# A change to a kernel

A Trainium2 kernel in Tile. Each change is traced through the code before it is run; then its result is given, and at the end why.

## The inputs

The reference program's inputs, by name, type and shape:

~~~text
L0_attn_x: float32 [2, 2048, 256]
L0_attn_lambdas: float32 [6, 1, 1, 256]
L0_attn_k_A: float32 [256, 64]
L0_attn_k_B: float32 [64, 256]
L0_attn_g_A: float32 [256, 128]
L0_attn_g_B: float32 [128, 256]
L0_attn_w_A: float32 [256, 64]
L0_attn_w_B: float32 [64, 256]
L0_attn_w_miu: float32 [1, 1, 256]
L0_attn_a_A: float32 [256, 64]
L0_attn_a_B: float32 [64, 256]
L0_attn_a_time: float32 [1, 1, 256]
L0_attn_x_A: float32 [256, 192]
L0_attn_x_B: float32 [6, 32, 256]
L0_attn_x_miu: float32 [1, 1, 256]
L0_attn_x_time: float32 [4, 64]
L0_attn_gn_gamma: float32 [256]
L0_attn_gn_beta: float32 [256]
L0_attn_rW: float32 [256, 256]
L0_attn_kW: float32 [256, 256]
L0_attn_vW: float32 [256, 256]
L0_attn_oW: float32 [256, 256]
L0_ffn_wi: float32 [1024, 256]
L0_ffn_bi: float32 [1024]
L0_ffn_wo: float32 [256, 1024]
L0_ffn_bo: float32 [256]
L0_ffn_lora_A: float32 [8, 16, 256]
L0_ffn_lora_B: float32 [8, 1024, 16]
L0_ffn_gate_w: float32 [8, 256]
L0_ffn_gate_b: float32 [8]
~~~

## The kernel

This version passes the check below. Parts that the changes do not touch are left out, as marked.

~~~python
import math
from contextlib import ExitStack
import concourse.bass as bass
import concourse.tile as tile
from concourse import mybir
from concourse.masks import make_identity
from concourse._compat import with_exitstack
F32 = mybir.dt.float32
U8 = mybir.dt.uint8
AF = mybir.ActivationFunctionType
ALU = mybir.AluOpType
AX = mybir.AxisListType
P = 128
# ... lines 14 to 25 stand in the diff
def timemix_gated_by_lora_experts(ctx: ExitStack, tc: tile.TileContext, a: dict, out: bass.AP):
    nc = tc.nc
    PS = bass.MemoryType.PSUM
    const = ctx.enter_context(tc.tile_pool(name="const", bufs=1))
    wp = ctx.enter_context(tc.tile_pool(name="weights", bufs=1))
    hold = ctx.enter_context(tc.tile_pool(name="hold", bufs=1))
    sb2 = ctx.enter_context(tc.tile_pool(name="sb2", bufs=2))
# ... lines 33 to 54 stand in the diff
    nc.sync.dma_start(out=cvec, in_=a["cvec"].rearrange("(m p) j -> p m j", p=P))
    gateb = const.tile([P, E], F32, name="gateb")
    nc.sync.dma_start(out=gateb, in_=a["gate_b"].partition_broadcast(P))
    def weight(name, rows=P):
        src = a[name]
        k, n = src.shape[0] // rows, src.shape[1]
        t = wp.tile([rows, k, n], F32, name=f"w_{name}")
        nc.sync.dma_start(out=t, in_=src.rearrange("(k p) n -> p k n", p=rows))
        return t
    gwT = weight("gateT")
    xA = weight("x_A")
    xB = weight("x_B", 96)
    rWT = weight("rWT")
    wkA = weight("wkA")
    wkB = weight("wkB")
    kWT = weight("kWT")
    load_x(1)
    aA = weight("a_A")
    aB = weight("a_B", 64)
    vWT = weight("vWT")
    gA = weight("g_A")
    gB = weight("g_B")
    oWT = weight("oWT")
    lAT = weight("lAT")
    lBT = weight("lBT")
    wiT = weight("wiT")
    woT = weight("woT")
    biT = const.tile([P, DFF // P], F32, name="biT")
    nc.sync.dma_start(out=biT, in_=a["bi"].rearrange("(k p) -> p k", p=P), allow_slow_non_contiguous=True)
    gamma = const.tile([P, C], F32, name="gamma")
    nc.sync.dma_start(out=gamma, in_=a["gn_gamma"].partition_broadcast(P))
    beta = const.tile([P, C], F32, name="beta")
    nc.sync.dma_start(out=beta, in_=a["gn_beta"].partition_broadcast(P))
    bo2 = const.tile([P, C], F32, name="bo2")
    nc.sync.dma_start(out=bo2, in_=a["bo"].partition_broadcast(P))
# ... lines 90 to 116 stand in the diff
        d = len(ap.shape)
        if d == 2:
            return ap.rearrange("p (n w h) -> p n w h", w=2, h=h)[:, :, which, :]
        return ap.rearrange("p m (n w h) -> p m n w h", w=2, h=h)[:, :, :, which, :]
    xtsel = const.tile([P, 2, H], F32, name="xtsel")
    nc.gpsimd.memset(xtsel, 0.0)
    for c in range(2):
        for par in range(2):
            rows = slice(64 * par, 64 * par + 64)
            nc.vector.tensor_copy(xtsel[rows, c, 2 * c + par : 2 * c + par + 1],
                                  cvec[rows, c, CV["x_time"] : CV["x_time"] + 1])
# ... lines 128 to 150 stand in the diff
        st = sb1.tile([P, NK, 6], F32, tag="bst", name=f"bst{i}")
        mv = sb1.tile([P, NK, 2], F32, tag="bmv", name=f"bmv{i}")
        for k in range(NK):
            nc.vector.bn_stats(st[:, k, :], xt[:, k, :])
            nc.vector.bn_aggr(mv[:, k, :], st[:, k, :])
        rstd = sb1.tile([P, NK], F32, tag="rstd", name=f"rstd{i}")
        nc.vector.tensor_scalar(rstd, mv[:, :, 1], LN_EPS, None, ALU.add)
        nc.scalar.activation(rstd, rstd, AF.Sqrt)
        nc.vector.reciprocal(rstd, rstd)
        xn = t512("ta", f"xn{i}", 4)
        for k in range(NK):
            nc.vector.tensor_scalar(xn[:, k, :], xt[:, k, :], mv[:, k, 0:1], rstd[:, k : k + 1],
                                    ALU.subtract, ALU.mult)
        yield
        xTp = psf(f"xTp{i}").rearrange("p (c t) -> p c t", c=2)
# ... lines 166 to 181 stand in the diff
                                           ALU.mult, ALU.add)
        yield
        lgp = psf(f"lgp{i}")[:, : NK * E].rearrange("p (k e) -> p k e", e=E)
        for k in range(NK):
            for c in range(2):
                nc.tensor.matmul(lgp[:, k, :], xT[:, c, k * P : (k + 1) * P], gwT[:, c, :],
                                 start=(c == 0), stop=(c == 1))
        lg = sb1.tile([P, NK, E], F32, tag="lg", name=f"lg{i}")
        nc.vector.tensor_tensor(lg, lgp, gateb.unsqueeze(1).broadcast_to([P, NK, E]), ALU.add)
        yield
        mixp = psf(f"mixp{i}").rearrange("p (m t) -> p m t", m=2)
        for m in range(2):
            for c in range(2):
                nc.tensor.matmul(mixp[:96, m, :], xA[:, c, m * 96 : (m + 1) * 96], xm[:, c, :],
                                 start=(c == 0), stop=(c == 1))
        mix = sb1.tile([96, 2, SUP], F32, tag="mix", name=f"mix{i}")
        nc.scalar.activation(mix, mixp[:96], AF.Tanh)
        mx = sb1.tile([P, NK], F32, tag="mx", name=f"mx{i}")
        nc.vector.tensor_reduce(mx, lg, AX.X, ALU.max)
        for k in range(NK):
            nc.vector.tensor_scalar(lg[:, k, :], lg[:, k, :], mx[:, k : k + 1], LOG_TINY,
                                    ALU.subtract, ALU.max)
        ex = sb1.tile([P, NK, E], F32, tag="ex", name=f"ex{i}")
        nc.scalar.activation(ex, lg, AF.Exp)
        yield
        gt = sb1.tile([P, NK, E, E], F32, tag="gt", name=f"gt{i}")
        ge = sb1.tile([P, NK, E, E], F32, tag="ge", name=f"ge{i}")
        other = lg.unsqueeze(2).broadcast_to([P, NK, E, E])
        own = lg.unsqueeze(3).broadcast_to([P, NK, E, E])
        nc.vector.tensor_tensor(gt, other, own, ALU.is_gt)
        nc.vector.tensor_tensor(ge, other, own, ALU.is_ge)
        nc.vector.tensor_tensor(ge, ge, lower.unsqueeze(1).broadcast_to([P, NK, E, E]), ALU.mult)
        nc.vector.tensor_tensor(gt, gt, ge, ALU.max)
        rank = sb1.tile([P, NK, E], F32, tag="rank", name=f"rank{i}")
        nc.vector.tensor_reduce(rank, gt, AX.X, ALU.add)
        oh = q["oh"] = sb2.tile([P, NK, 2, E], F32, tag="oh", name=f"oh{i}")
        for s in range(2):
            nc.vector.tensor_scalar(oh[:, :, s, :], rank, float(s), None, ALU.is_equal)
        den = sb1.tile([P, NK], F32, tag="den", name=f"den{i}")
        nc.vector.tensor_reduce(den, ex, AX.X, ALU.add)
        nc.vector.reciprocal(den, den)
        nc.vector.scalar_tensor_tensor(ex, rank, 2.0, ex, ALU.is_lt, ALU.mult)
        vsum = q["vsum"] = sb2.tile([P, NK], F32, tag="vsum", name=f"vsum{i}")
        nc.vector.tensor_reduce(vsum, ex, AX.X, ALU.add)
        nc.vector.tensor_tensor(vsum, vsum, den, ALU.mult)
        yield
        def mixed(g):
            r0, m = 32 * (g % 3), g // 3
            mp = psf(f"miu{i}_{g}").rearrange("p (c t) -> p c t", c=2)
            for c in range(2):
                nc.tensor.matmul(mp[:, c, :], xB[r0 : r0 + 32, m, c * P : (c + 1) * P],
                                 mix[r0 : r0 + 32, m, :], start=True, stop=True)
            xd = t512("ta", f"xd{i}_{g}", 4)
            for c in range(2):
                nc.vector.scalar_tensor_tensor(xd[:, c, :], mp[:, c, :], cv("lam", c, g), dx[:, c, :],
                                               ALU.add, ALU.mult)
            nc.gpsimd.tensor_add(xd, xd, xT)
            return xd
        def project(w, src, name, extra=None):
            p = psf(name).rearrange("p (c t) -> p c t", c=2)
# ... lines 242 to 249 left out
        AR = q["AR"] = sb2.tile([P, 2, 516], F32, tag="AR", name=f"AR{i}", bufs=3)
        BK = q["BK"] = sb2.tile([P, 2, 2 * SUP], F32, tag="BK", name=f"BK{i}", bufs=3)
        rv = AR[:, 1, 1:513].rearrange("p (c t) -> p c t", c=2)
        av = AR[:, 0, 0:512].rearrange("p (c t) -> p c t", c=2)
        bv = BK[:, 0, :].rearrange("p (c t) -> p c t", c=2)
        kv = BK[:, 1, :].rearrange("p (c t) -> p c t", c=2)
# ... lines 256 to 259 left out
        wkp = psf(f"wkp{i}")[:, :SUP]
# ... lines 261 to 264 left out
        wk = sb1.tile([P, SUP], F32, tag="wk", name=f"wk{i}")
# ... lines 266 to 270 left out
        kraw = sb1.tile([P, 2, SUP], F32, tag="kraw", name=f"kraw{i}")
        nc.scalar.copy(kraw, kp)
        ksq = t512("ta", f"ksq{i}", 4)
        nc.gpsimd.tensor_mul(ksq, kraw, kraw)
        yield
        nc.scalar.copy(rv, project(rWT, xr, f"rp{i}"))
        yield
        zp = psf(f"zp{i}").rearrange("p (c t) -> p c t", c=2)
        for co in range(2):
            nc.tensor.matmul(zp[:, co, :], wkB[0:64, 0, co * P : (co + 1) * P], wk[0:64, :], start=True, stop=True)
        dec = q["dec"] = sb2.tile([P, 2 * SUP], F32, tag="dec", name=f"dec{i}")
        dec3 = dec.rearrange("p (c t) -> p c t", c=2)
        for co in range(2):
            nc.scalar.activation(dec3[:, co, :], zp[:, co, :], AF.Sigmoid, bias=cv("w_miu", co))
        nc.vector.tensor_scalar(dec, dec, 2.0**-114, math.exp(-0.5), ALU.max, ALU.mult)
        yield
        ssp = psf(f"ssp{i}")[:, :SUP]
        for c in range(2):
            nc.tensor.matmul(ssp, ones, ksq[:, c, :], start=(c == 0), stop=(c == 1))
        rn = sb1.tile([P, SUP], F32, tag="rn", name=f"rn{i}")
        nc.vector.tensor_scalar(rn, ssp, 1e-24, None, ALU.max)
        nc.vector.reciprocal(rn, rn)
        yield
        xa = mixed(4)
        yield
        aap = psf(f"aap{i}")[:64, :SUP]
        for c in range(2):
            nc.tensor.matmul(aap, aA[:, c, :], xa[:, c, :], start=(c == 0), stop=(c == 1))
        aa = sb1.tile([64, SUP], F32, tag="aa", name=f"aa{i}")
        nc.scalar.copy(aa, aap)
        yield
        xg = mixed(5)
        yield
        agp = psf(f"agp{i}").rearrange("p (c t) -> p c t", c=2)
        for co in range(2):
            nc.tensor.matmul(agp[:, co, :], aB[:, 0, co * P : (co + 1) * P], aa, start=True, stop=True)
        ag = sb1.tile([P, 2, SUP], F32, tag="ag", name=f"ag{i}")
        for co in range(2):
            nc.scalar.activation(ag[:, co, :], agp[:, co, :], AF.Sigmoid, bias=cv("a_time", co))
        yield
        ggp = psf(f"ggp{i}")[:, :SUP]
        for c in range(2):
            nc.tensor.matmul(ggp, gA[:, c, :], xg[:, c, :], start=(c == 0), stop=(c == 1))
        gg = q["gg"] = sb2.tile([P, SUP], F32, tag="gg", name=f"gg{i}", bufs=3)
        nc.scalar.activation(gg, ggp, AF.Tanh)
        yield
        xv = mixed(3)
        yield
        vp = psf(f"vp{i}").rearrange("p (k c) -> p k c", k=NK)
        for k in range(NK):
            for c in range(2):
                nc.tensor.matmul(vp[:, k, :], xv[:, c, k * P : (k + 1) * P], vWT[:, c, :],
                                 start=(c == 0), stop=(c == 1))
        V = q["V"] = sb2.tile([P, NK, C], F32, tag="V", name=f"V{i}", bufs=3)
        nc.scalar.copy(V, vp)
        nc.scalar.activation(rn, rn, AF.Sqrt)
        sq = t512("ta", f"sq{i}", 4)
        nc.scalar.activation(sq, dec3, AF.Sqrt)
        yield
        kn = t512("ta", f"kn{i}", 4)
        nc.gpsimd.tensor_mul(kn, kraw, rn.unsqueeze(1).broadcast_to([P, 2, SUP]))
        nc.scalar.mul(av, kn, -1.0)
        nc.vector.scalar_tensor_tensor(bv, ag, 2.0, kn, ALU.mult, ALU.mult)
# ... lines 334 to 344 stand in the diff
            for c in range(2):
                nc.tensor.matmul(bop[:, k, :], rk[:, c, k * P : (k + 1) * P], xtsel[:, c, :],
                                 start=(c == 0), stop=(c == 1))
        bon = q["bon"] = sb2.tile([P, NK * H], F32, tag="bon", name=f"bon{i}", bufs=3)
        nc.vector.tensor_copy(bon, bop.rearrange("p k h -> p (k h)"))
        yield
# ... lines 351 to 381 stand in the diff
            first = bpv[:, :, 0:1].unsqueeze(1).broadcast_to([P, 2, np_, h])
            second = bpv[:, :, 1:2].unsqueeze(1).broadcast_to([P, 2, np_, h])
            qa = runs(AR[:, :, 0 : 2 * SUP], h, 1)
# ... lines 385 to 519 stand in the diff
        nc.vector.tensor_tensor(heads(Y), heads(Y), per_head(gmean), ALU.subtract)
        ysq = t512("tc", f"ysq{i}")
        nc.scalar.activation(ysq, Y, AF.Square)
        yield
        gvar = sb1.tile([P, KH], F32, tag="gvar", name=f"gvar{i}")
        nc.vector.tensor_reduce(gvar, heads(ysq), AX.X, ALU.add)
        nc.vector.tensor_scalar(gvar, gvar, 1.0 / HS, GN_EPS, ALU.mult, ALU.add)
        nc.scalar.activation(gvar, gvar, AF.Sqrt)
        nc.vector.reciprocal(gvar, gvar)
        nc.vector.tensor_tensor(heads(Y), heads(Y), per_head(gvar), ALU.mult)
        nc.gpsimd.tensor_mul(Y, Y, gamma.unsqueeze(1).broadcast_to([P, NK, C]))
        nc.gpsimd.tensor_add(Y, Y, beta.unsqueeze(1).broadcast_to([P, NK, C]))
        bonv = t512("tc", f"bonv{i}")
        nc.gpsimd.tensor_mul(heads(bonv), heads(V), per_head(q["bon"]))
        nc.gpsimd.tensor_add(Y, Y, bonv)
        yield
        yield
        gp = psf(f"gp{i}").rearrange("p (k c) -> p k c", k=NK)
        for k in range(NK):
            nc.tensor.matmul(gp[:, k, :], q["gg"][:, k * P : (k + 1) * P], gB[:, 0, :], start=True, stop=True)
        nc.vector.tensor_tensor(Y, Y, gp, ALU.mult)
        yield
        ygp = psf(f"ygp{i}").rearrange("p (c t) -> p c t", c=2)
        for c in range(2):
            for k in range(NK):
                nc.tensor.transpose(ygp[:, c, k * P : (k + 1) * P], Y[:, k, c * P : (c + 1) * P], ident)
        yg = t512("tc", f"yg{i}")
        nc.scalar.copy(yg, ygp)
        yield
        op = psf(f"op{i}").rearrange("p (k c) -> p k c", k=NK)
        for k in range(NK):
            for c in range(2):
                nc.tensor.matmul(op[:, k, :], yg[:, c, k * P : (k + 1) * P], oWT[:, c, :],
                                 start=(c == 0), stop=(c == 1))
# ... lines 554 to 560 stand in the diff
        q = data[i]
        xT, oh, vsum = q["xT"], q["oh"], q["vsum"]
        lap = psf(f"lap{i}")[:, : NK * P].rearrange("p (k r) -> p k r", k=NK)
        for k in range(NK):
            for c in range(2):
                nc.tensor.matmul(lap[:, k, :], xT[:, c, k * P : (k + 1) * P], lAT[:, c, :],
                                 start=(c == 0), stop=(c == 1))
        la = t512("tf", f"la{i}").rearrange("p k (s r) -> p k s r", s=2)
        for k in range(NK):
            for s in range(2):
                nc.vector.tensor_tensor(
                    la[:, k, s, :].rearrange("p (e r) -> p e r", r=R),
                    lap[:, k, :].rearrange("p (e r) -> p e r", r=R),
                    oh[:, k, s, :].unsqueeze(2).broadcast_to([P, E, R]), ALU.mult)
        yield
        latp = psf(f"latp{i}").rearrange("p (s t) -> p s t", s=2)
        for s in range(2):
            for k in range(NK):
                nc.tensor.transpose(latp[:, s, k * P : (k + 1) * P], la[:, k, s, :], ident)
        lat = t512("tf", f"lat{i}")
        nc.scalar.copy(lat, latp)
        yield
        hT = sb1.tile([P, DFF // P, SUP], F32, tag="hT", name=f"hT{i}")
        for f in range(DFF // P):
            fc = slice(f * P, (f + 1) * P)
            basep = psf(f"basep{i}_{f}")[:, :SUP]
            for c in range(2):
                nc.tensor.matmul(basep, wiT[:, c, fc], xT[:, c, :], start=(c == 0), stop=(c == 1))
            base = sb2.tile([P, SUP], F32, tag="base", name=f"base{i}_{f}")
            nc.scalar.activation(base, basep, AF.Identity, bias=biT[:, f : f + 1])
            yield
            lop = psf(f"lop{i}_{f}").rearrange("p (s t) -> p s t", s=2)
            nc.tensor.matmul(lop, lBT[:, 0, fc], lat, start=True, stop=True)
            hs = sb2.tile([P, 2, SUP], F32, tag="hs", name=f"hs{i}_{f}")
            nc.vector.tensor_tensor(hs, lop, base.unsqueeze(1).broadcast_to([P, 2, SUP]), ALU.add)
            nc.scalar.activation(hs, hs, AF.Relu)
            nc.gpsimd.tensor_add(hT[:, f, :], hs[:, 0, :], hs[:, 1, :])
            yield
        gate = q["gate"] = t512("gate", f"gate{i}")
        for k in range(NK):
            fop = psf(f"fop{i}_{k}")[:, :C]
            for f in range(DFF // P):
                nc.tensor.matmul(fop, hT[:, f, k * P : (k + 1) * P], woT[:, f, :],
                                 start=(f == 0), stop=(f == DFF // P - 1))
            nc.vector.tensor_tensor(gate[:, k, :], fop, bo2, ALU.add)
            yield
        sg = t512("tf", f"sg{i}")
        for k in range(NK):
            nc.scalar.activation(sg[:, k, :], gate[:, k, :], AF.Sigmoid, scale=vsum[:, k : k + 1])
# ... lines 610 to 619 stand in the diff
            if next(part[2], part) is part:
                live.remove(part)
def kernel(**inputs):
    import numpy as np
    import concourse.bacc as bacc
    from concourse.bass_utils import run_bass_kernel_spmd
    g = {k[3:]: np.asarray(v) for k, v in inputs.items()}
    at = {k[5:]: v for k, v in g.items() if k.startswith("attn_")}
    ff = {k[4:]: v for k, v in g.items() if k.startswith("ffn_")}
    flat = {
        "x": at["x"].reshape(B * T, C),
        "cvec": np.stack([*at["lambdas"].reshape(6, C), at["x_miu"].reshape(C), at["w_miu"].reshape(C),
                          at["a_time"].reshape(C), at["x_time"].reshape(C)], axis=1),
        "x_A": at["x_A"],
        "x_B": at["x_B"].reshape(192, C),
        "rWT": at["rW"].T, "kWT": at["kW"].T, "vWT": at["vW"].T, "oWT": at["oW"].T,
        "wkA": np.concatenate([at["w_A"], at["k_A"]], axis=1),
        "wkB": np.concatenate([at["w_B"], at["k_B"]], axis=0),
        "a_A": at["a_A"], "a_B": at["a_B"], "g_A": at["g_A"], "g_B": at["g_B"],
        "gn_gamma": at["gn_gamma"], "gn_beta": at["gn_beta"],
        "gateT": ff["gate_w"].T, "gate_b": ff["gate_b"],
        "lAT": ff["lora_A"].reshape(E * R, C).T,
        "lBT": ff["lora_B"].transpose(0, 2, 1).reshape(E * R, DFF),
        "wiT": ff["wi"].T, "bi": ff["bi"], "woT": ff["wo"].T, "bo": ff["bo"],
    }
    nc = bacc.Bacc("TRN2", target_bir_lowering=False, num_devices=1)
    arrays, args = {}, {}
    for name, v in flat.items():
        v = np.ascontiguousarray(v)
        arrays[f"in_{name}"] = v
        args[name] = nc.dram_tensor(f"in_{name}", v.shape, mybir.dt.from_np(v.dtype), kind="ExternalInput").ap()
    out = nc.dram_tensor("out_0", (B, T, C), F32, kind="ExternalOutput").ap()
    with tile.TileContext(nc) as tc:
        timemix_gated_by_lora_experts(tc, args, out)
    r = run_bass_kernel_spmd(nc, [arrays], core_ids=[0])
    return r.results[0]["out_0"]
~~~

## The check

Each version is built for the chip and then run in the instruction-level simulator with its race detector on. The run must end, and the outputs must be finite and agree with the reference within bounds. A version can fail by a data race, a semaphore race, a deadlock, NaN or inf, wrong values, a read of memory that it has not written, or a refusal by the build. The simulator fills memory that was never written with NaN and refuses most reads of bytes that still belong to an earlier tile. Tile gives a tile its slot at its first write; tiles of one tag take their slots in the order in which the code first writes them, while other ready work may be reordered; a deadlock over slots is found when the kernel is built.

## Change 1, to the kernel above

~~~diff
--- before.py
+++ after.py
@@ -14,12 +14,15 @@
 B, T, C = 2, 2048, 256
 H, HS = 4, 64
 DFF, E, R = 1024, 8, 16
+L = 64
 SUP = 256
-NK = SUP // P
-LEVELS = [1, 2, 4, 8, 16, 32, 64]
+NK = SUP // (B * L)
+NCH = SUP // L
+LEVELS = [1, 2, 4, 8, 16, 32]
+LMAX = LEVELS[-1]
 LN_EPS = 1e-5
 GN_EPS = 1e-5 * H
-DW = 132
+DW = 66
 LOG_TINY = -87.3365
 CV = {"lam": 0, "x_miu": 6, "w_miu": 7, "a_time": 8, "x_time": 9}
 @with_exitstack
@@ -33,22 +36,23 @@
     sb1 = ctx.enter_context(tc.tile_pool(name="sb1", bufs=1))
     ps_f = ctx.enter_context(tc.tile_pool(name="ps_f", bufs=2, space=PS))
     ps_lev = ctx.enter_context(tc.tile_pool(name="ps_lev", bufs=2, space=PS))
-    ps_inv = ctx.enter_context(tc.tile_pool(name="ps_inv", bufs=2, space=PS))
-    ps_ch = ctx.enter_context(tc.tile_pool(name="ps_ch", bufs=2, space=PS))
+    ps_inv = ctx.enter_context(tc.tile_pool(name="ps_inv", bufs=1, space=PS))
+    ps_ch = ctx.enter_context(tc.tile_pool(name="ps_ch", bufs=1, space=PS))
     def psf(name):
         return ps_f.tile([P, 512], F32, tag="f", name=name)
     def t512(tag, name, bufs=None):
         return sb2.tile([P, 2, SUP], F32, tag=tag, name=name, bufs=bufs)
-    xin = a["x"].rearrange("(b n k p) c -> b n p k c", b=B, k=NK, p=P)
-    xout = out.rearrange("b (n k p) c -> b n p k c", k=NK, p=P)
-    NSUP = T // SUP
-    blocks = [(b, n) for n in range(NSUP) for b in range(B)]
+    xin = a["x"].rearrange("(b n k p) c -> b n p k c", b=B, k=NK, p=L)
+    xout = out.rearrange("b (n k p) c -> b n p k c", k=NK, p=L)
+    NBLK = B * T // SUP
     xs_t = {}
+    def half(b):
+        return slice(L * b, L * b + L)
     def load_x(i):
-        if i < len(blocks) and i not in xs_t:
-            b, n = blocks[i]
+        if i < NBLK and i not in xs_t:
             t = sb2.tile([P, NK, C], F32, tag="x", name=f"x{i}", bufs=4)
-            nc.sync.dma_start(out=t, in_=xin[b, n])
+            for b in range(B):
+                nc.sync.dma_start(out=t[half(b)], in_=xin[b, i])
             xs_t[i] = t
     load_x(0)
     cvec = const.tile([P, 2, 10], F32, name="cvec")
@@ -90,27 +94,31 @@
     nc.vector.tensor_scalar(bo2, bo2, 2.0, None, ALU.mult)
     ident = const.tile([P, P], F32, name="ident")
     make_identity(nc, ident)
+    eye = const.tile([P, L], F32, name="eye")
+    for b in range(B):
+        nc.vector.tensor_copy(eye[half(b)], ident[half(b), half(b)])
     ones = const.tile([P, P], F32, name="ones")
     nc.gpsimd.memset(ones, 1.0)
     lower = const.tile([P, E, E], F32, name="lower")
     nc.gpsimd.memset(lower, 1.0)
     nc.gpsimd.affine_select(out=lower, in_=lower, compare_op=ALU.is_gt, fill=0.0, base=0,
                             pattern=[[1, E], [-1, E]], channel_multiplier=0)
-    mask = const.tile([P, len(LEVELS), 64], U8, name="mask")
-    maskT = const.tile([P, len(LEVELS), 64], U8, name="maskT")
+    mask = const.tile([P, len(LEVELS), LMAX], U8, name="mask")
+    maskT = const.tile([P, len(LEVELS), LMAX], U8, name="maskT")
     for m, second in ((mask, 0), (maskT, 1)):
-        mf = t512("ta", f"mf{second}", 4).rearrange("p a t -> p (a t)")[:, : len(LEVELS) * 64]
+        mf = t512("ta", f"mf{second}", 4).rearrange("p a t -> p (a t)")[:, : len(LEVELS) * LMAX]
         nc.gpsimd.memset(mf, 1.0)
         for li, h in enumerate(LEVELS):
-            n, lo = 64 // h, second * h
-            mv = mf[:, li * 64 : (li + 1) * 64].rearrange("p (n h) -> p n h", h=h)
-            nc.gpsimd.affine_select(out=mv, in_=mv, compare_op=ALU.is_ge, fill=0.0, base=-lo,
-                                    pattern=[[-2 * h, n], [0, h]], channel_multiplier=1)
-            nc.gpsimd.affine_select(out=mv, in_=mv, compare_op=ALU.is_ge, fill=0.0, base=lo + h - 1,
-                                    pattern=[[2 * h, n], [0, h]], channel_multiplier=-1)
-        nc.vector.tensor_copy(m, mf.rearrange("p (l c) -> p l c", c=64))
+            n, lo = LMAX // h, second * h
+            for b in range(B):
+                mv = mf[half(b), li * LMAX : (li + 1) * LMAX].rearrange("p (n h) -> p n h", h=h)
+                nc.gpsimd.affine_select(out=mv, in_=mv, compare_op=ALU.is_ge, fill=0.0, base=-lo,
+                                        pattern=[[-2 * h, n], [0, h]], channel_multiplier=1)
+                nc.gpsimd.affine_select(out=mv, in_=mv, compare_op=ALU.is_ge, fill=0.0, base=lo + h - 1,
+                                        pattern=[[2 * h, n], [0, h]], channel_multiplier=-1)
+        nc.vector.tensor_copy(m, mf.rearrange("p (l c) -> p l c", c=LMAX))
     def mask_of(m, li, h, k):
-        n = 64 // h
+        n = LMAX // h
         v = m[:, li, :].rearrange("p (n h) -> p n h", h=h)
         return v.unsqueeze(1).broadcast_to([P, k, n, h])
     def runs(ap, h, which):
@@ -128,23 +136,21 @@
     def cv(name, c, j=0):
         k = CV[name] + j
         return cvec[:, c, k : k + 1]
-    Dbuf = [hold.tile([P, 2, 8, DW], F32, name=f"D{j}") for j in range(4)]
-    M1buf = [hold.tile([P, 4, P], F32, name=f"M1_{j}") for j in range(2)]
-    RLbuf = [hold.tile([P, 2 * NK, 2], F32, name=f"RL{j}") for j in range(3)]
-    STbuf = [[hold.tile([P, 2, P], F32, name=f"ST{b}_{j}") for j in range(2)] for b in range(B)]
-    for t in Dbuf + M1buf + RLbuf + STbuf[0] + STbuf[1]:
+    Dbuf = [hold.tile([P, 2, 8 * NK, DW], F32, name=f"D{j}") for j in range(2)]
+    M1buf = [hold.tile([P, NK, H, L], F32, name=f"M1_{j}") for j in range(2)]
+    STbuf = [hold.tile([P, 2, B, L], F32, name=f"ST_{j}") for j in range(2)]
+    for t in Dbuf + M1buf + STbuf:
         nc.gpsimd.memset(t, 0.0)
-    xT_last = {}
+    first = hold.tile([P, 2, NCH, L], F32, name="first")
+    nc.gpsimd.memset(first, 0.0)
+    xT_last = [first]
     data = {}
-    state = [0] * B
-    count = {"D": 0, "M1": 0}
+    state = [0]
+    count = {"M1": 0}
     def take(bufs, kind):
         count[kind] += 1
         return bufs[count[kind] % len(bufs)]
-    def head_cols(pair, par):
-        return slice(pair * P + par * 64, pair * P + par * 64 + 64)
     def front(i):
-        b, n = blocks[i]
         q = data[i] = {}
         load_x(i + 1)
         xt = q["x"] = xs_t.pop(i)
@@ -166,16 +172,17 @@
         for c in range(2):
             for k in range(NK):
                 nc.tensor.transpose(xTp[:, c, k * P : (k + 1) * P], xn[:, k, c * P : (c + 1) * P], ident)
-        xTb = sb2.tile([P, 2, SUP + 1], F32, tag="xT", name=f"xT{i}", bufs=3)
-        if n == 0:
-            nc.vector.memset(xTb[:, :, 0:1], 0.0)
-        else:
-            nc.vector.tensor_copy(xTb[:, :, 0:1], xT_last[b][:, :, SUP : SUP + 1])
-        nc.scalar.copy(xTb[:, :, 1:], xTp)
-        xT_last[b] = xTb
-        xT = q["xT"] = xTb[:, :, 1:]
+        xT = q["xT"] = sb2.tile([P, 2, SUP], F32, tag="xT", name=f"xT{i}", bufs=3)
+        nc.scalar.copy(xT, xTp)
         dx = sb1.tile([P, 2, SUP], F32, tag="dx", name=f"dx{i}")
-        nc.gpsimd.tensor_sub(dx, xTb[:, :, 0:SUP], xT)
+        xj = xT.rearrange("p c (j t) -> p c j t", t=L)
+        dj = dx.rearrange("p c (j t) -> p c j t", t=L)
+        xm_, dm = xT.rearrange("p c (j t) -> p (c j) t", t=L), dx.rearrange("p c (j t) -> p (c j) t", t=L)
+        nc.gpsimd.tensor_sub(dm[:, :, 1:], xm_[:, :, 0 : L - 1], xm_[:, :, 1:])
+        nc.gpsimd.tensor_sub(dj[:, :, B:, 0:1], xj[:, :, 0 : NCH - B, L - 1 : L], xj[:, :, B:, 0:1])
+        before = xT_last[0]
+        nc.gpsimd.tensor_sub(dj[:, :, 0:B, 0:1], before[:, :, NCH - B :, L - 1 : L], xj[:, :, 0:B, 0:1])
+        xT_last[0] = xj
         xm = t512("ta", f"xm{i}", 4)
         for c in range(2):
             nc.vector.scalar_tensor_tensor(xm[:, c, :], dx[:, c, :], cv("x_miu", c), xT[:, c, :],
@@ -334,11 +341,6 @@
         nc.gpsimd.tensor_mul(kv, kn, sq)
         rk = t512("ta", f"rk{i}", 4)
         nc.gpsimd.tensor_mul(rk, kn, rv)
-        RL = q["RL"] = RLbuf[i % len(RLbuf)]
-        lastr = q["lastr"] = AR[:, 1, 1:513].rearrange("p (m t) -> p m t", t=P)[:, :, P - 1 : P]
-        for par in range(2):
-            rows = slice(64 * par, 64 * par + 64)
-            nc.vector.tensor_copy(RL[rows, :, par : par + 1], lastr[rows])
         yield
         bop = psf(f"bop{i}")[:, : NK * H].rearrange("p (k h) -> p k h", h=H)
         for k in range(NK):
@@ -351,31 +353,42 @@
     def levels(i):
         q = data[i]
         AR, BK = q["AR"], q["BK"]
-        Ds, Xs, Zs = [], [], []
-        for k in range(NK):
-            Ds.append(take(Dbuf, "D"))
-            Xs.append(sb2.tile([P, 4, P], F32, tag="X", name=f"X{i}_{k}", bufs=2))
-            Zs.append(sb2.tile([P, 4, P], F32, tag="Z", name=f"Z{i}_{k}", bufs=4))
-            for t in (Xs[k], Zs[k]):
-                nc.gpsimd.tensor_copy(t, ident.unsqueeze(1).broadcast_to([P, 4, P]))
-        q["D"], q["Z"] = Ds, Zs
+        D = q["D"] = Dbuf[i % 2]
+        X = sb1.tile([P, NK, H, L], F32, tag="X", name=f"X{i}")
+        Z = q["Z"] = sb2.tile([P, NK, H, L], F32, tag="Z", name=f"Z{i}")
+        nc.gpsimd.tensor_copy(X.rearrange("p k e t -> p (k e) t"),
+                              eye.unsqueeze(1).broadcast_to([P, NK * H, L]))
         bp = q["dec"]
-        def products(li, h, k):
-            D = Ds[k]
-            levp = [ps_lev.tile([P, 2, 2, P], F32, tag="lev", name=f"lev{i}_{k}_{h}_{par}") for par in range(2)]
-            for pair in range(2):
-                c0 = pair * SUP + k * P
-                for key in range(2):
-                    for par in range(2):
-                        rows = slice(64 * par, 64 * par + 64)
-                        nc.tensor.matmul(
-                            levp[par][:, pair, key, :].rearrange("p (q n h) -> p q n h", q=2, h=h),
-                            BK[rows, key, c0 : c0 + P], runs(AR[rows, :, c0 : c0 + P], h, 1),
-                            start=True, stop=True)
+        def products(li, h):
+            levp = [ps_lev.tile([P, 8 * NK, LMAX], F32, tag="lev", name=f"lev{i}_{h}_{par}") for par in range(2)]
+            out_ = [t.rearrange("p (m q) (n h) -> p m q n h", q=2, h=h) for t in levp]
+            for k in range(NK):
+                for pair in range(2):
+                    for key in range(2):
+                        for b in range(B):
+                            for par in range(2):
+                                rows, c0 = half(par), ((pair * NK + k) * B + b) * L
+                                nc.tensor.matmul(out_[par][half(b), (k * 2 + pair) * 2 + key],
+                                                 BK[rows, key, c0 : c0 + L],
+                                                 runs(AR[rows, :, c0 : c0 + L], h, 1), start=True, stop=True)
             for par in range(2):
                 nc.vector.copy_predicated(
-                    runs(D[:, par, :, 0:P], h, 1), mask_of(mask, li, h, 8),
-                    levp[par].rearrange("p a b (q n h) -> p (a b q) n h", q=2, h=h))
+                    runs(D[:, par, :, 0:L], h, 1), mask_of(mask, li, h, 8 * NK),
+                    levp[par].rearrange("p m (n h) -> p m n h", h=h))
+        def last_queries():
+            lp = [ps_lev.tile([P, 4 * NK, 1], F32, tag="lev", name=f"last{i}_{par}") for par in range(2)]
+            for k in range(NK):
+                for pair in range(2):
+                    for key in range(2):
+                        for b in range(B):
+                            for par in range(2):
+                                rows, c0 = half(par), ((pair * NK + k) * B + b) * L
+                                nc.tensor.matmul(lp[par][half(b), (k * 2 + pair) * 2 + key, :],
+                                                 BK[rows, key, c0 : c0 + L], AR[rows, 1, c0 + L : c0 + L + 1],
+                                                 start=True, stop=True)
+            for par in range(2):
+                nc.vector.tensor_copy(
+                    D[:, par].rearrange("p (m q) v -> p m q v", q=2)[:, :, 1, L : L + 1], lp[par])
         def decay_on(h, bp):
             np_ = SUP // h
             bpv = bp.rearrange("p (n w) -> p n w", w=2)
@@ -385,135 +398,166 @@
             nc.vector.tensor_tensor(qa, qa, first, ALU.mult)
             ka = runs(BK, h, 0)
             nc.gpsimd.tensor_mul(ka, ka, second)
-            nbp = sb2.tile([P, np_], F32, tag=f"bp{2 * h}", name=f"bp{i}_{2 * h}", bufs=3 if h == 64 else 1)
+            nbp = sb2.tile([P, np_], F32, tag=f"bp{2 * h}", name=f"bp{i}_{2 * h}", bufs=3 if h == LMAX else 1)
             nc.gpsimd.tensor_mul(nbp, bpv[:, :, 0], bpv[:, :, 1])
             return nbp
+        def each():
+            for e in range(H):
+                for k in range(NK):
+                    for b in range(B):
+                        yield e, k, b
+        def Nt(e, k, b):
+            return D[half(b), e % 2, (k * 2 + e // 2) * 4, 0:L]
+        def inv_tile(name):
+            t = ps_inv.tile([P, NK, 512], F32, tag="inv", name=name)
+            return (t[:, :, 0 : H * LMAX], t[:, 0, H * LMAX : (1 + NK) * H * LMAX].rearrange("p (k c) -> p k c", k=NK),
+                    t[:, :, 0 : H * L])
+        def by_head(t, h):
+            return t.rearrange("p k (e n h) -> p k e n h", e=H, h=h)
+        def flat(t, h, which):
+            return runs(t.rearrange("p k e t -> p (k e) t"), h, which)
+        def first_inverse():
+            m1 = by_head(inv_tile(f"n{i}")[0], 1)
+            for e, k, b in each():
+                nc.tensor.matmul(m1[half(b), k, e], Nt(e, k, b), runs(eye[half(b)], 1, 0), start=True, stop=True)
+            nc.vector.copy_predicated(flat(X, 1, 0).rearrange("p (k e) n h -> p k e (n h)", k=NK),
+                                      maskT[:, 0, :].unsqueeze(1).unsqueeze(1).broadcast_to([P, NK, H, LMAX]),
+                                      m1.rearrange("p k e n h -> p k e (n h)"))
+        def first_transpose():
+            zp = inv_tile(f"zt{i}")[2].rearrange("p k (e t) -> p k e t", t=L)
+            for e, k, b in each():
+                nc.tensor.matmul(zp[half(b ^ k), k, e], X[half(b), k, e, :], eye[half(b)], start=True, stop=True)
+            nc.scalar.copy(Z, zp)
         M1s = {}
-        def inverse1(li, h, k):
-            D, X, Z = Ds[k], Xs[k], Zs[k]
-            Nt = [D[:, par, 4 * pair, 0:P] for par in range(2) for pair in range(2)]
-            m1p = ps_inv.tile([P, 4, 64], F32, tag="inv", name=f"m1p{i}_{k}_{h}")
-            for hd in range(4):
-                nc.tensor.matmul(m1p[:, hd, :].rearrange("p (n h) -> p n h", h=h), Nt[hd],
-                                 runs(ident if h == 1 else X[:, hd, :], h, 0), start=True, stop=True)
-            m1v = m1p.rearrange("p m (n h) -> p m n h", h=h)
-            if h == 1:
-                nc.vector.copy_predicated(runs(X, h, 0), mask_of(maskT, li, h, 4), m1v)
-                Nall = D.rearrange("p a (b m) v -> p (a b) m v", m=4)[:, :, 0, 0:P]
-                nc.vector.copy_predicated(runs(Z, h, 1), mask_of(mask, li, h, 4), runs(Nall, h, 1))
-            else:
-                M1s[k] = take(M1buf, "M1")
-                nc.scalar.copy(runs(M1s[k], h, 0), m1v)
-        def inverse2(li, h, k):
-            M1, X, Z = M1s[k], Xs[k], Zs[k]
-            xz = ps_inv.tile([P, 2, 4, 64], F32, tag="inv", name=f"xz{i}_{k}_{h}")
-            for hd in range(4):
-                if h < 64:
-                    nc.tensor.matmul(xz[:, 0, hd, :].rearrange("p (n h) -> p n h", h=h), Z[:, hd, :],
-                                     runs(M1[:, hd, :], h, 0), start=True, stop=True)
-                nc.tensor.matmul(xz[:, 1, hd, :].rearrange("p (n h) -> p n h", h=h), M1[:, hd, :],
-                                 runs(Z[:, hd, :], h, 1), start=True, stop=True)
-            if h < 64:
-                nc.vector.copy_predicated(runs(X, h, 0), mask_of(maskT, li, h, 4),
-                                          xz[:, 0].rearrange("p m (n h) -> p m n h", h=h))
-            nc.vector.copy_predicated(runs(Z, h, 1), mask_of(mask, li, h, 4),
-                                      xz[:, 1].rearrange("p m (n h) -> p m n h", h=h))
+        def inverse1(li, h):
+            m1 = inv_tile(f"m1p{i}_{h}")[0]
+            m1h = by_head(m1, h)
+            for e, k, b in each():
+                nc.tensor.matmul(m1h[half(b ^ k), k, e], Nt(e, k, b), runs(X[half(b), k, e, :], h, 0),
+                                 start=True, stop=True)
+            M1 = M1s[0] = take(M1buf, "M1")
+            for k in range(NK):
+                nc.scalar.copy(runs(M1[:, k], h, 0), m1h[:, k])
+        def inverse2(li, h):
+            M1 = M1s[0]
+            xp, zp, _ = inv_tile(f"xz{i}_{h}")
+            xh, zh = by_head(xp, h), by_head(zp, h)
+            if h < LMAX:
+                for e, k, b in each():
+                    nc.tensor.matmul(xh[half(b), k, e], Z[half(b ^ k), k, e, :], runs(M1[half(b ^ k), k, e, :], h, 0),
+                                     start=True, stop=True)
+            for k in range(NK):
+                for e in range(H):
+                    for b in range(B):
+                        nc.tensor.matmul(zh[half(b), k, e], M1[half(b), k, e, :], runs(Z[half(b), k, e, :], h, 1),
+                                         start=True, stop=True)
+            for k in range(NK):
+                if h < LMAX:
+                    nc.vector.copy_predicated(runs(X[:, k], h, 0), mask_of(maskT, li, h, H), xh[:, k])
+                nc.vector.copy_predicated(runs(Z[:, k], h, 1), mask_of(mask, li, h, H), zh[:, k])
         todo = [None] + list(enumerate(LEVELS)) + [None]
         for now, before in zip(todo[1:], todo[:-1]):
             if now:
-                products(*now, 0)
-                yield
-                products(*now, 1)
+                products(*now)
                 bp = decay_on(now[1], bp)
-                if now[1] == 64:
-                    q["bp"] = bp
-                    nc.vector.tensor_tensor(q["lastr"], q["lastr"], bp.unsqueeze(2), ALU.mult)
                 yield
             if before:
-                for k in range(NK):
-                    inverse1(*before, k)
+                if before[1] == 1:
+                    first_inverse()
                     yield
-                if before[1] > 1:
-                    for k in range(NK):
-                        inverse2(*before, k)
-                        yield
+                    first_transpose()
+                    yield
+                else:
+                    inverse1(*before)
+                    yield
+                    inverse2(*before)
+                    yield
+        q["bp"] = bp
+        last_queries()
+        lastr = AR[:, 1, 1:513].rearrange("p (m t) -> p m t", t=L)[:, :, L - 1 : L]
+        nc.vector.tensor_tensor(lastr, lastr, bp.unsqueeze(2), ALU.mult)
+        yield
     def chunks(i):
-        b, n = blocks[i]
         q = data[i]
-        AR, BK, RL, V, bp, xt = q["AR"], q["BK"], q["RL"], q["V"], q["bp"], q["x"]
+        AR, BK, V, xt = q["AR"], q["BK"], q["V"], q["x"]
+        D, Z = q["D"], q["Z"]
+        bpk = q["bp"].rearrange("p (a k b) -> p a k b", a=2, k=NK)
         Y = sb1.tile([P, NK, C], F32, tag="Y", name=f"Y{i}")
-        for k in range(NK):
-            D, Z = q["D"][k], q["Z"][k]
-            D6 = D.rearrange("p a (b y q) v -> p a b y q v", b=2, y=2)
-            S = STbuf[b][state[b] % 2]
-            Sn = STbuf[b][(state[b] + 1) % 2]
-            state[b] += 1
-            chp = ps_ch.tile([P, 512], F32, tag="ch", name=f"rhsp{i}_{k}")
-            for pair in range(2):
-                c0 = pair * SUP + k * P
-                for key in range(2):
-                    j = 256 + (pair * 2 + key) * 2
-                    nc.tensor.matmul(chp[:, j : j + 2], BK[:, key, c0 : c0 + P], RL[:, pair * NK + k, :],
-                                     start=True, stop=True)
-                nc.tensor.matmul(chp[:, pair * P : (pair + 1) * P], AR[:, 0, c0 : c0 + P], S[:, pair, :],
-                                 start=True, stop=False)
-                for par in range(2):
-                    nc.tensor.matmul(chp[:, head_cols(pair, par)], D6[:, par, pair, 1, 0, 0:P],
-                                     V[:, k, head_cols(pair, par)], start=False, stop=(par == 1))
-            rhs = sb1.tile([P, C], F32, tag="rhs", name=f"rhs{i}_{k}")
-            nc.scalar.copy(rhs, chp[:, :C])
-            for par in range(2):
-                nc.vector.tensor_copy(
-                    D6[:, par, :, :, 1, P : P + 1],
-                    chp[:, 256:264].rearrange("p (a y r) -> p a y r", a=2, y=2)[:, :, :, par : par + 1])
-            yield
+        YS = t512("tc", f"YS{i}")
+        def of_head(ap, e):
+            return ap[:, e * L : (e + 1) * L]
+        def pair_matrix(k, b, par, pair, key, query):
+            return D[half(b), par, ((k * 2 + pair) * 2 + key) * 2 + query, query : query + L]
+        def ch_tile(name):
+            return ps_ch.tile([P, 2, 512], F32, tag="ch", name=name)[:, :, 0:P].rearrange("p z (a j) -> p z a j", a=2)
+        for k in range(NK):
+            S = STbuf[state[0] % 2]
+            Sn = STbuf[(state[0] + 1) % 2]
+            state[0] += 1
+            Sd = sb1.tile([P, 2, B, L], F32, tag="Sd", name=f"Sd{i}_{k}")
+            nc.gpsimd.tensor_mul(Sd, S, bpk[:, :, k, :].unsqueeze(3).broadcast_to([P, 2, B, L]))
+            def carried(dst, query, flip):
+                for pair in range(2):
+                    for b in range(B):
+                        for par in range(2):
+                            c0 = ((pair * NK + k) * B + b) * L + query
+                            nc.tensor.matmul(dst[half(b ^ flip), par, pair, :], AR[half(par), query, c0 : c0 + L],
+                                             S[half(par), pair, b, :], start=True, stop=True)
+            rvp = psf(f"rvp{i}_{k}")[:, 0:C]
+            for e in range(H):
+                for b in range(B):
+                    nc.tensor.matmul(of_head(rvp[half(b ^ k)], e), pair_matrix(k, b, e % 2, e // 2, 1, 0),
+                                     of_head(V[half(b), k, :], e), start=True, stop=True)
+            RV = sb1.tile([P, C], F32, tag="RV", name=f"RV{i}_{k}")
+            nc.scalar.copy(RV, rvp)
             BTp = psf(f"BTp{i}_{k}").rearrange("p (a y s) -> p a y s", a=2, y=2)
             for pair in range(2):
-                c0 = pair * SUP + k * P
+                c0 = (pair * NK + k) * B * L
                 for key in range(2):
                     nc.tensor.transpose(BTp[:, pair, key, :], BK[:, key, c0 : c0 + P], ident)
             BT = sb1.tile([P, 2, 2, P], F32, tag="BT", name=f"BT{i}_{k}")
             nc.scalar.copy(BT, BTp)
             yield
-            up = ps_ch.tile([P, 512], F32, tag="ch", name=f"up{i}_{k}")
+            rp = ch_tile(f"rhsp{i}_{k}")
+            carried(rp, 0, k)
+            rhs = sb1.tile([P, C], F32, tag="rhs", name=f"rhs{i}_{k}")
+            nc.vector.tensor_tensor(rhs.rearrange("p (a z j) -> p z a j", a=2, z=2), rp,
+                                    RV.rearrange("p (a z j) -> p z a j", a=2, z=2), ALU.add)
+            yield
+            up = ps_ch.tile([P, 2, 512], F32, tag="ch", name=f"up{i}_{k}")[:, 0, 0:C]
+            for e in range(H):
+                for b in range(B):
+                    nc.tensor.matmul(of_head(up[half(b)], e), Z[half(b ^ k), k, e, :], of_head(rhs[half(b ^ k)], e),
+                                     start=True, stop=True)
+            U = sb1.tile([P, C], F32, tag="U", name=f"U{i}_{k}")
+            nc.scalar.copy(U, up)
+            yield
+            sp = ch_tile(f"sp{i}_{k}")
             for pair in range(2):
-                for par in range(2):
-                    nc.tensor.matmul(up[:, head_cols(pair, par)], Z[:, 2 * par + pair, :],
-                                     rhs[:, head_cols(pair, par)], start=True, stop=True)
-            U = sb1.tile([P, C], F32, tag="U", name=f"U{i}_{k}")
-            nc.scalar.copy(U, up[:, :C])
+                for key, val in ((1, V[:, k, :]), (0, U)):
+                    for par in range(2):
+                        for b in range(B):
+                            nc.tensor.matmul(sp[half(par), b, pair, :], BT[half(b), pair, key, half(par)],
+                                             of_head(val[half(b)], 2 * pair + par), start=(key == 1), stop=(key == 0))
+            nc.vector.tensor_tensor(Sn.rearrange("p a b j -> p b a j"), sp, Sd.rearrange("p a b j -> p b a j"), ALU.add)
             yield
-            sp = ps_ch.tile([P, 512], F32, tag="ch", name=f"sp{i}_{k}")
-            for pair in range(2):
-                pc = slice(pair * P, (pair + 1) * P)
-                nc.tensor.matmul(sp[:, pc], BT[:, pair, 1, :], V[:, k, pc], start=True, stop=False)
-                nc.tensor.matmul(sp[:, pc], BT[:, pair, 0, :], U[:, pc], start=False, stop=True)
-            for pair in range(2):
-                for par in range(2):
-                    rows = slice(64 * par, 64 * par + 64)
-                    m = pair * NK + k
-                    nc.vector.scalar_tensor_tensor(
-                        Sn[rows, pair, par * 64 : par * 64 + 64], S[rows, pair, par * 64 : par * 64 + 64],
-                        bp[rows, m : m + 1], sp[rows, head_cols(pair, par)], ALU.mult, ALU.add)
-            yield
-            yp = ps_ch.tile([P, 512], F32, tag="ch", name=f"yp{i}_{k}")
-            for pair in range(2):
-                c0 = pair * SUP + k * P
-                nc.tensor.matmul(yp[:, pair * P : (pair + 1) * P], AR[:, 1, 1 + c0 : 1 + c0 + P], S[:, pair, :],
-                                 start=True, stop=False)
-                for par in range(2):
-                    hc = head_cols(pair, par)
-                    nc.tensor.matmul(yp[:, hc], D6[:, par, pair, 1, 1, 1 : P + 1], V[:, k, hc],
-                                     start=False, stop=False)
-                    nc.tensor.matmul(yp[:, hc], D6[:, par, pair, 0, 1, 1 : P + 1], U[:, hc],
-                                     start=False, stop=(par == 1))
-            nc.scalar.copy(Y[:, k, :], yp[:, :C])
+            yp = psf(f"yp{i}_{k}")[:, 0:C]
+            for e in range(H):
+                for key, val in ((1, V[:, k, :]), (0, U)):
+                    for b in range(B):
+                        nc.tensor.matmul(of_head(yp[half(b)], e), pair_matrix(k, b, e % 2, e // 2, key, 1),
+                                         of_head(val[half(b)], e), start=(key == 1), stop=(key == 0))
+            nc.scalar.copy(Y[:, k, :], yp)
+            ys = ch_tile(f"ys{i}_{k}")
+            carried(ys, 1, 0)
+            nc.scalar.copy(YS[:, k, :].rearrange("p (a z j) -> p z a j", a=2, z=2), ys)
             yield
         KH = NK * H
         def heads(t):
             return t.rearrange("p k (h j) -> p (k h) j", j=HS)
         def per_head(t):
             return t.unsqueeze(2).broadcast_to([P, KH, HS])
+        nc.gpsimd.tensor_add(Y, Y, YS)
         gmean = sb1.tile([P, KH], F32, tag="gmean", name=f"gmean{i}")
         nc.vector.tensor_reduce(gmean, heads(Y), AX.X, ALU.add)
         nc.vector.tensor_scalar(gmean, gmean, 1.0 / HS, None, ALU.mult)
@@ -554,7 +598,8 @@
         gate = q["gate"]
         nc.vector.tensor_tensor(gate, op, gate, ALU.mult)
         nc.gpsimd.tensor_add(xt, xt, gate)
-        nc.sync.dma_start(out=xout[b, n], in_=xt)
+        for b in range(B):
+            nc.sync.dma_start(out=xout[b, i], in_=xt[half(b)])
         del data[i]
         yield
     def experts(i):
@@ -610,10 +655,10 @@
             nc.vector.scalar_tensor_tensor(gate[:, k, :], gate[:, k, :], vsum[:, k : k + 1], sg[:, k, :],
                                            ALU.mult, ALU.mult)
         yield
-    steps = {front: 22, levels: 36, chunks: 16, experts: 22}
-    for i in range(-1, len(blocks) + 1):
+    steps = {front: 22, levels: 19, chunks: 16, experts: 22}
+    for i in range(-1, NBLK + 1):
         live = [[0.0, 1.0 / steps[f], f(j)] for f, j in ((chunks, i - 1), (levels, i), (experts, i), (front, i + 1))
-                if 0 <= j < len(blocks)]
+                if 0 <= j < NBLK]
         while live:
             part = min(live, key=lambda s: s[0])
             part[0] += part[1]
~~~

### Trace

1. Hunks in order.
- Constants: `L=64`, `NK=2`, `NCH=4`, `LEVELS` up to 32, `DW=66`.
- Pools: `ps_inv` and `ps_ch` go to one buffer; x is loaded per batch into `half(b)`; `NBLK=16`.
- New `eye`; masks are 32 wide, built per half.
- `Dbuf` 2×[P,2,16,66], `M1buf`, `STbuf`, new `first`; `RLbuf` removed.
- `xT` loses its extra column; `dx` comes from three subtractions.
- `levels`: new `products`, `last_queries`, `inv_tile`, inverses with flip `b^k`.
- `chunks`: `Sd`, `RV`, `YS`, `carried`, `ch_tile`.
- Store per half; `steps`.

2. PSUM space. `ps_f` 2×1 bank; `lev` [P,16,32] f32 = 2048 B, 2×1; `inv` [P,2,512] 2 banks; `ch` 2 banks. The total is 8 of 8. SBUF shrinks: D goes from 4×8448 B to 2×8448 B, while `RV`, `Sd` and `first` add 1, 1 and 2 KiB.

3. Token layout. `xin` has n = 2048/128 = 16 = `NBLK`. Column of `xT` = k·128+b·64+t, so chunk j = 2k+b. `dm[:,:,1:]` covers t=1..63. `dj[:,:,2:,0]` takes token 63 of chunks 0,1 (same b, previous k). `dj[:,:,0:2,0]` takes chunks 2,3 of the previous block; at i=0 that is `first`, set to zero by its memset. All of `dx` is written. `xT{i}` is last read by front(i+1) and experts(i), both in round i, which three slots cover.

4. Masks. `affine_select` on `mf[half(1)]` gives the wanted pattern only if the channel index counts from the operand's first partition. The Trainium skill does not say. With an absolute index the h=1 condition p−2n≤0 (n≤31) fails on partitions 64..127 and batch 1 comes out wrong. This stays an open risk. `mf` is memset in full before the selects.

5. Do two row tiles write one bank and quadrant? The Trainium skill, "PSUM — Partial Sum Buffer", reports a collision measured for different row tiles on one bank × quadrant, and quotes the vendor's stricter wording for a whole bank.
- `products`, `last_queries`: rows `half(par)`, bank `levp[par]`; one row tile per bank.
- `carried`: rows `half(par)`, bank `par`. `sp`: rows `half(b)`, bank `b`.
- `each()` loops: bank k, rows b, output `half(b)` or `half(b^k)`; one row tile per half of a bank.
- `inverse2`, bank 0: `xh` k=0 has rows b into half b; `zh` has rows b into half b. Bank 1: rows b^1 into half b only.
- `rvp`, `up`, `yp`: one bank, the halves map one to one.
No quadrant receives two row tiles within one of these tiles. Both row tiles do share a bank in the last three items, on disjoint quadrants. A new tile in the slot waits for the readers of the old one.

6. Accumulation bits. `sp`: for pair 0, `start=(key == 1)` fires once per (bank b, half par), then key 0 adds; pair 1 starts only after pair 0 is complete, and the clear leaves data. `yp`: per e, key 1 starts on each half, key 0 adds, then the next e. In `inverse2` every matmul is single; `xp` uses columns 0:128 and `zp` 128:384 of bank 0, disjoint.

7. D indexing. Output slot ((2k+pair)·2+key)·2+q runs 0..15; `c0` = pair·256+k·128+b·64, from 0 to 448. Moving operand [64,2,n,h] with n·h=32 matches `out_`. `Nt` slot (2k+e//2)·4 is key 0, q 0 with par=e%2, so e=2·pair+par, the head of `of_head`. `Dbuf[i % 2]`: levels(i) writes while chunks(i−1) reads the other buffer. In columns 0:64, entries outside the masks keep their memset zero.

8. Is the last query still unscaled when it is read after the levels? `last_queries` reads `AR[rows,1,c0+64]`, at most column 512, written by `rv` (1:513). In `AR`, `decay_on` scales only `runs(...,h,1)`; a column that is a multiple of 64 lies in run 0 for every h≤32, or, for column 512, outside the scaled view, so it is untouched. `BK` has all six decays by then. `lastr *= bp` follows as a write after the matmul reads, ordered by Tile. `bp` after h=32 has 256/32=8 columns ordered (pair,k,b), matching `lastr` and `bpk`. `lp` [P,8,1] is written in all 8 slots on both halves. The matmuls have one fp32 column; the Trainium skill does not say that this is refused, and the builder's check is not printed.

9. Inverses. `X` starts as `eye`. `first_inverse` puts N, the transpose of `Nt`, into the even columns under `maskT`. `first_transpose` writes Z=Xᵀ on `half(b^k)`; k=0 and k=1 each fill both halves, columns 0:256, so `nc.scalar.copy(Z, zp)` reads only written bytes. `inverse1` leaves M1 flipped. `xh` contracts `Z[half(b^k)]` with `M1[half(b^k)]` and lands unflipped like X. `zh` uses `half(b)` for M1, Z and output, so it stays in the flipped frame; the masks repeat per half if step 4 holds. Stale run-1 columns of M1 produce rows that `mask` discards, and they are finite after the memset. At h=32 `xp` is neither written nor read.

10. Chunks, k=1. `rvp[half(b^1)]` and `carried(rp, 0, 1)` are both flipped; `"p (a z j) -> p z a j"` gives column (2·pair+par)·64. `up[half(b)]` contracts flipped Z with flipped `rhs` and lands unflipped, as `V` and `BT` are. `Sn` = `sp` + `Sd` in [p,b,pair,j]. `ys` reads the old `S` with `query`=1, columns c0+1..c0+64; column 0 of `AR[:,1]` is never read. `state` alternates 0,1 per chunk, and S is zero at the start. `ch` tiles are read only on columns 0:128, or 0:256 of bank 0, all written. GpSimd touches `S`, `Y`, `YS` in SBUF only; each VectorE op has at most one PSUM input.

11. Slots. Tag `tc`, two slots: `YS`, `ysq`, `bonv`, `yg`. `tensor_add(Y, Y, YS)` frees `YS` before `bonv`; `ysq` is freed by the `gvar` reduce before `yg`. `rvp`, `BTp`, `yp` are each copied out before their `yield`, as is every `inv`, `lev` and `ch` tile, so no reader stands behind a later allocation. `Z` has two slots for rounds i and i+1; `X` is done within levels(i). `levels` yields 6+12+1=19. Most of lines 242–270 are left out; they address tokens by column only as far as the printed uses show.

12. Weighing. No fault certain on the printed lines was found. Possible ones, in the order met: a builder refusal of the one-column matmuls or a 4-D operand; a bank conflict if the detector judges row tiles per whole bank; wrong values if the `affine_select` channel index is absolute. The riskiest new access is the pair of row tiles writing bank 0 in `inverse2`, closed by `zh[half(b), k, e]` taking `M1[half(b)]`, the same row-to-quadrant map as `xh` at k=0. The version is expected to pass.

Verdict before the run: it passes the check (chance of passing: 64 in 100).

### Result

The version passed the check. It also gave the right result on a Trainium2 chip.

## Why change 1 passed

A near version failed with a data race:

~~~text
PsumBankConflict: PSUM bank conflict (core 0): PE WRITE(xz0_2_717) and the earlier PE WRITE(xz0_2_717) both use PSUM bank 5, partitions 0-31, and nothing orders them: the earlier instruction is PE instruction #252 and engine PE is only synchronized with PE instructions through #228. PSUM collision: two Tensor Engine matmuls from different row tiles (stationary operands at SBUF partitions 64 and 0, tiling mode 64x64) write the same PSUM bank quadrant (partitions 0-63 and 0-63) without ordering. The PE array runs different row tiles of one tiling mode concurrently; on trn2 this is NRT error 1004 (PSUM_COLLISION) at 4 or more fp32 columns per matmul and silently wrong sums at 1-2 columns.
[cut]
~~~

From that version to this one (the hunks that bear on the fault; 5 others are left out):

~~~diff
--- before.py
+++ after.py
@@ -411,5 +411,6 @@
         def inv_tile(name):
             t = ps_inv.tile([P, NK, 512], F32, tag="inv", name=name)
-            return t[:, :, 0 : H * LMAX], t[:, :, H * LMAX : 2 * H * LMAX], t[:, :, 0 : H * L]
+            return (t[:, :, 0 : H * LMAX], t[:, 0, H * LMAX : (1 + NK) * H * LMAX].rearrange("p (k c) -> p k c", k=NK),
+                    t[:, :, 0 : H * L])
         def by_head(t, h):
             return t.rearrange("p k (e n h) -> p k e n h", e=H, h=h)
~~~

The weakest place is `inverse2`, which writes two products into one `inv` tile. The `xh` matmuls take the stationary operand `Z[half(b ^ k), k, e, :]` and write `half(b)`. The `zh` matmuls take `M1[half(b), k, e, :]` and also write `half(b)`. At k=1 the two row-to-output maps are opposite.

In the near version `zp` was `t[:, :, H * LMAX : 2 * H * LMAX]`, so both k=1 products shared the tile's second bank. For b=0, `xh` came from partition 64 and `zh` from partition 0, both onto partitions 0-63. That matches the message on `xz0_2_717`: "partitions 64 and 0", bank 5; with `inverse2` as printed, no other pair in that tile does this.

The same matmuls stand in the passing version. `t[:, 0, H * LMAX : (1 + NK) * H * LMAX]` protects them: all of `zp` sits in columns 128:384 of the first bank, beside `xh` at k=0, whose map is the same. The second bank holds only `xh` at k=1.

The deciding rule comes from the message: unordered matmuls from different row tiles of one tiling mode may not write one bank quadrant. The Trainium skill, "PSUM — Partial Sum Buffer", reports that collision as measured, but also quotes the vendor that different row tiles cannot access one bank at the same time, whatever the quadrant. This version shares banks on disjoint quadrants and gave the right result on the chip.

The trace in hindsight. Step 5 decided it, by mapping stationary rows to output halves bank by bank; step 6 supplied the placement of `zp` at 128:384 of bank 0, and step 12 named `inverse2`, where the near version broke, though it pointed at bank 0 of the tile and the near version broke in the second bank.

The result settles three open doubts. The build accepts the one-column matmuls of `last_queries` (step 8). The per-half `affine_select` masks give right values, in the simulator and on the chip (step 4). The detector judges row tiles per quadrant, as the message words it, and not per whole bank (steps 5 and 12).

Step 11 rested in part on left-out lines and said so.

To carry over. When matmuls are cut to 64-row operands and several products share a PSUM tile, list for each bank and output half the start partition of every stationary operand. Two different start partitions in one tiling mode onto the same bank and quadrant, with nothing ordering them, collide even on disjoint columns.
